# A change to a kernel

A Trainium2 kernel in Tile for eight cores. Each change is traced through the code before it is run; then its result is given, and at the end why.

## The reference

~~~python
import numpy as np
import jax
import jax.numpy as jnp
def _softmax(x, axis=-1):
    return jax.nn.softmax(x, axis=axis)
def _gelu(x):
    return jax.nn.gelu(x, approximate=True)
def _silu(x):
    return jax.nn.silu(x)
def _sigmoid(x):
    return jax.nn.sigmoid(x)
def _layernorm(x, axis=-1, eps=1e-05):
    m = jnp.mean(x, axis=axis, keepdims=True)
    v = jnp.var(x, axis=axis, keepdims=True)
    return (x - m) / jnp.sqrt(v + eps)
def _scatter_add(tgt, idx, src, axis=0):
    return tgt.at[idx].add(src)
def _segment_sum(src, seg, n):
    return jax.ops.segment_sum(src, seg, n)
kernel_name = 'mk_seq_preln_d1_jaxref_r8_90b794'
def setup_float32(seed: int=0):
    np.random.seed(seed)
    _w = jnp.asarray
    def _L0_attn_setup():
        import jax, jax.numpy as jnp
        import numpy as np
        N_HEAD = 16
        PAGE_SIZE = 32
        ROPE_THETA = 10000.0
        def _rope_tables(T, D, dtype):
            inv = 1.0 / ROPE_THETA ** (np.arange(0, D, 2, dtype=np.float32) / D)
            ang = np.outer(np.arange(T, dtype=np.float32), inv)
            return (jnp.asarray(np.cos(ang), dtype), jnp.asarray(np.sin(ang), dtype))
        def _apply_rope(x, cos, sin):
            x1 = x[..., 0::2]
            x2 = x[..., 1::2]
            c = cos[None, :, None, :]
            s = sin[None, :, None, :]
            out = jnp.stack([x1 * c - x2 * s, x1 * s + x2 * c], axis=-1)
            return out.reshape(x.shape)
        key = jax.random.key(0)
        ks = jax.random.split(key, 6)
        B, T, E = (2, 256, 128)
        L = E // 2
        sc = lambda fan: 1.0 / np.sqrt(fan)
        return {'x': jax.random.normal(ks[0], (B, T, E), jnp.float32), 'wq': jax.random.normal(ks[1], (E, E), jnp.float32) * sc(E), 'w_down': jax.random.normal(ks[2], (E, L), jnp.float32) * sc(E), 'wk_up': jax.random.normal(ks[3], (L, E), jnp.float32) * sc(L), 'wv_up': jax.random.normal(ks[4], (L, E), jnp.float32) * sc(L), 'wo': jax.random.normal(ks[5], (E, E), jnp.float32) * sc(E)}
    _L0_attn_in = _L0_attn_setup()
    def _L0_ffn_setup():
        import jax, jax.numpy as jnp
        import numpy as np
        E = 8
        K = 2
        D = 128
        F = 512
        FS = 256
        B, S = (2, 128)
        key = jax.random.key(0)
        ks = jax.random.split(key, 8)
        scale = jnp.float32(0.02)
        return {'x': jax.random.normal(ks[0], (B, S, D), jnp.float32), 'gate_w': jax.random.normal(ks[1], (E, D), jnp.float32) * scale, 'gate_k': jax.random.normal(ks[2], (E, D, F), jnp.float32) * scale, 'up_k': jax.random.normal(ks[3], (E, D, F), jnp.float32) * scale, 'down_k': jax.random.normal(ks[4], (E, F, D), jnp.float32) * scale, 'sh_gate': jax.random.normal(ks[5], (D, FS), jnp.float32) * scale, 'sh_up': jax.random.normal(ks[6], (D, FS), jnp.float32) * scale, 'sh_down': jax.random.normal(ks[7], (FS, D), jnp.float32) * scale}
    _L0_ffn_in = _L0_ffn_setup()
    _d = {'L0_attn_x': _L0_attn_in['x'], 'L0_attn_wq': _L0_attn_in['wq'], 'L0_attn_w_down': _L0_attn_in['w_down'], 'L0_attn_wk_up': _L0_attn_in['wk_up'], 'L0_attn_wv_up': _L0_attn_in['wv_up'], 'L0_attn_wo': _L0_attn_in['wo'], 'L0_ffn_gate_w': _L0_ffn_in['gate_w'], 'L0_ffn_gate_k': _L0_ffn_in['gate_k'], 'L0_ffn_up_k': _L0_ffn_in['up_k'], 'L0_ffn_down_k': _L0_ffn_in['down_k'], 'L0_ffn_sh_gate': _L0_ffn_in['sh_gate'], 'L0_ffn_sh_up': _L0_ffn_in['sh_up'], 'L0_ffn_sh_down': _L0_ffn_in['sh_down']}
    _x0 = _d['L0_attn_x']
    _d['L0_attn_x'] = jax.random.normal(jax.random.fold_in(jax.random.key(0), 1), (4, 1024, 128), dtype=_x0.dtype)
    del _x0
    return _d
def reference_float32(L0_attn_x, L0_attn_wq, L0_attn_w_down, L0_attn_wk_up, L0_attn_wv_up, L0_attn_wo, L0_ffn_gate_w, L0_ffn_gate_k, L0_ffn_up_k, L0_ffn_down_k, L0_ffn_sh_gate, L0_ffn_sh_up, L0_ffn_sh_down):
    def _L0_attn_ref(x, wq, w_down, wk_up, wv_up, wo):
        import jax, jax.numpy as jnp
        import numpy as np
        N_HEAD = 16
        PAGE_SIZE = 32
        ROPE_THETA = 10000.0
        def _rope_tables(T, D, dtype):
            inv = 1.0 / ROPE_THETA ** (np.arange(0, D, 2, dtype=np.float32) / D)
            ang = np.outer(np.arange(T, dtype=np.float32), inv)
            return (jnp.asarray(np.cos(ang), dtype), jnp.asarray(np.sin(ang), dtype))
        def _apply_rope(x, cos, sin):
            x1 = x[..., 0::2]
            x2 = x[..., 1::2]
            c = cos[None, :, None, :]
            s = sin[None, :, None, :]
            out = jnp.stack([x1 * c - x2 * s, x1 * s + x2 * c], axis=-1)
            return out.reshape(x.shape)
        B, T, E = x.shape
        H = N_HEAD
        D = E // H
        q = (x @ wq).reshape(B, T, H, D)
        lat = x @ w_down
        k = (lat @ wk_up).reshape(B, T, H, D)
        v = (lat @ wv_up).reshape(B, T, H, D)
        cos, sin = _rope_tables(T, D, x.dtype)
        q = _apply_rope(q, cos, sin)
        k = _apply_rope(k, cos, sin)
        scale = 1.0 / jnp.sqrt(jnp.asarray(D, x.dtype))
        scores = jnp.einsum('bqhd,bkhd->bhqk', q, k) * scale
        pages = jnp.arange(T) // PAGE_SIZE
        allowed = pages[None, :] <= pages[:, None]
        scores = jnp.where(allowed[None, None], scores, jnp.finfo(scores.dtype).min)
        attn = jax.nn.softmax(scores, axis=-1)
        out = jnp.einsum('bhqk,bkhd->bqhd', attn, v).reshape(B, T, E)
        return out @ wo
    def _L0_ffn_ref(x, gate_w, gate_k, up_k, down_k, sh_gate, sh_up, sh_down):
        import jax, jax.numpy as jnp
        import numpy as np
        E = 8
        K = 2
        D = 128
        F = 512
        FS = 256
        B, S = (2, 128)
        b, s, d = x.shape
        xt = x.reshape(-1, d)
        logits = xt @ gate_w.T
        scores = jax.nn.softmax(logits, axis=-1)
        topk_w, topk_i = jax.lax.top_k(scores, K)
        combine = (jax.nn.one_hot(topk_i, E, dtype=xt.dtype) * topk_w[..., None]).sum(axis=1)
        g = jnp.einsum('nd,edf->enf', xt, gate_k)
        u = jnp.einsum('nd,edf->enf', xt, up_k)
        a = jax.nn.silu(g) * u
        eo = jnp.einsum('enf,efd->end', a, down_k)
        y = jnp.einsum('end,ne->nd', eo, combine)
        shared = jax.nn.silu(xt @ sh_gate) * (xt @ sh_up) @ sh_down
        return (y + shared).reshape(b, s, d)
    x = L0_attn_x
    x = x + _L0_attn_ref(_layernorm(x, axis=-1), L0_attn_wq, L0_attn_w_down, L0_attn_wk_up, L0_attn_wv_up, L0_attn_wo)
    x = x + _L0_ffn_ref(_layernorm(x, axis=-1), L0_ffn_gate_w, L0_ffn_gate_k, L0_ffn_up_k, L0_ffn_down_k, L0_ffn_sh_gate, L0_ffn_sh_up, L0_ffn_sh_down)
    return x
_drawn_inputs = setup_float32
def setup_float32(seed=0):
    import zlib
    import numpy as np
    out = dict(_drawn_inputs(seed))
    spreads = {}
    factors = {'L0_ffn_gate_w': 8.0,
     'L0_ffn_gate_k': 8.0,
     'L0_ffn_up_k': 8.0,
     'L0_ffn_down_k': 8.0,
     'L0_ffn_sh_gate': 6.953,
     'L0_ffn_sh_up': 6.86,
     'L0_ffn_sh_down': 6.874}
    for name, (base, spread) in spreads.items():
        noise = np.random.default_rng([zlib.crc32(name.encode()), seed]).standard_normal(out[name].shape)
        drawn = base * np.exp(spread * noise) if base else spread * noise
        out[name] = jnp.asarray(drawn.astype(out[name].dtype))
    for name, factor in factors.items():
        out[name] = (out[name] * factor).astype(out[name].dtype)
    return out
def setup_inputs():
    return {k: jnp.asarray(v).astype(jnp.bfloat16) for k, v in setup_float32(0).items()}
def reference(**inputs):
    out = reference_float32(**{k: v.astype(jnp.float32) for k, v in inputs.items()})
    return jax.tree.map(lambda v: v.astype(jnp.bfloat16), out)
~~~

## The kernel

This version passes the check below. Parts that the changes do not touch are left out, as marked.

~~~python
import numpy as np
import ml_dtypes
from contextlib import ExitStack
from concourse import mybir, bass
BF = mybir.dt.bfloat16
F32 = mybir.dt.float32
I32 = mybir.dt.int32
ACT = mybir.ActivationFunctionType
ALU = mybir.AluOpType
AX = mybir.AxisListType
B, T, E, H, D = 4, 1024, 128, 16, 8
NE, F, FS = 8, 512, 256
EPS = 1e-5
SCALE = float(1.0 / np.sqrt(D))
SAFE = 70.0
def _guard_tabs():
    e = np.arange(128)
    hb = (e[:, None] // 8 == e[None, :] // 8).astype(np.float32)
    q, key = np.arange(128)[:, None], np.arange(256)[None, :]
    nm = np.where(key // 32 <= q // 16, 0.0, -1e30)
    return np.concatenate([hb, nm, np.ones((128, 1))], axis=1).astype(np.float32)
def input_shard_spec():
    return {"L0_attn_x": (("core_a", "core_b"), None, None)}
def _rope():
    inv = 1.0 / 10000.0 ** (np.arange(0, D, 2, dtype=np.float32) / D)
    ang = np.outer(np.arange(T, dtype=np.float32), inv)
    e = np.arange(E)
    cos = np.cos(ang)[:, (e % D) // 2].T
    sin = np.sin(ang)[:, (e % D) // 2].T * np.where(e % 2 == 0, -1.0, 1.0)[:, None]
    return np.stack([cos, sin], axis=1).astype(ml_dtypes.bfloat16)
def _consts():
    c = np.zeros((128, 320), np.float32)
    c[:, 0:128] = np.eye(128)
    key, q = np.arange(128)[:, None], np.arange(64)[None, :]
    c[:, 128:192] = (key // 32) <= (q // 16)
    c[:, 192:256] = c[:, 128:192]
    for h in range(16):
        c[8 * h:8 * h + 8, 256 + h] = 1.0
    return c.astype(ml_dtypes.bfloat16)
def kernel(tc, ins, outs):
# ... lines 41 to 45 left out
    sg, su, sd = ins["L0_ffn_sh_gate"], ins["L0_ffn_sh_up"], ins["L0_ffn_sh_down"]
# ... lines 47 to 50 left out
    with tc.sbuf_pool(name="w", bufs=1) as W, tc.sbuf_pool(name="wk", bufs=2) as K, \
            tc.psum_pool(name="ps", bufs=1) as PS, ExitStack() as stack:
        PA = stack.enter_context(tc.psum_pool(name="pa", bufs=1))
        def ps2(name, dtype=F32, shape=None):
            return PA.tile(shape or [128, 1024], dtype, tag="s", bufs=2, name=name)
        def psp(name, dtype=F32, shape=None):
            return PA.tile(shape or [128, 512], dtype, tag="p", bufs=1, name=name)
        def pst(name, dtype=F32, shape=None):
            return PS.tile(shape or [128, 512], dtype, tag="t", bufs=1, name=name)
        epst = W.tile([128, 1], F32, name="epst")
        nc.vector.memset(epst[:], EPS)
        zt = W.tile([128, 512], BF, name="zt")
        nc.vector.memset(zt[:], 0.0)
        wsq = W.tile([128, 1], F32, name="wsq")
        s2_pe = nc.tensor.snap((nc.tensor.partition_id() & 1) * 2)
        s2_dv = nc.vector.snap((nc.vector.partition_id() & 1) * 2)
        xt = W.tile([128, 2, 4, E], BF, name="xt")
        xr = x[0].rearrange("(hh p i) e -> hh p (i e)", i=4, hh=2)
        nc.sync.dma_start(out=xt[:, 0].rearrange("p i e -> p (i e)"), in_=xr[0])
        cst = W.tile([128, 320], BF, name="cst")
        nc.scalar.dma_start(out=cst[:], in_=cst_d[:])
        wd_s = W.tile([E, 64], BF, name="wd_s")
        nc.scalar.dma_start(out=wd_s[:], in_=wd[:])
        nc.sync.dma_start(out=xt[:, 1].rearrange("p i e -> p (i e)"), in_=xr[1])
        wkv_s = W.tile([64, 2, E], BF, name="wkv_s")
# ... lines 76 to 78 left out
        wq2 = W.tile([E, 2, E], BF, name="wq2")
        nc.sync.dma_start(out=wq2[:, 0], in_=wq[:])
        ropek = W.tile([128, 2, T], BF, name="ropek")
# ... lines 82 to 84 left out
        wo_s = W.tile([E, E], BF, name="wo_s")
        nc.sync.dma_start(out=wo_s[:], in_=wo[:])
        id32 = W.tile([128, 128], F32, name="id32")
        nc.sync.dma_start(out=id32[:], in_=id32_d[:])
        gtab = W.tile([128, 385], F32, name="gtab")
        nc.sync.dma_start(out=gtab[:], in_=gt_d[:])
        gw_s = W.tile([NE, E], BF, name="gw_s")
        nc.sync.dma_start(out=gw_s[:], in_=gw[:])
        sgu_s = W.tile([E, 2, FS], BF, name="sgu_s")
        nc.sync.dma_start(out=sgu_s[:, 0], in_=sg[:])
        nc.sync.dma_start(out=sgu_s[:, 1], in_=su[:])
        sd_s = W.tile([128, 2, E], BF, name="sd_s")
        nc.sync.dma_start(out=sd_s[:], in_=sd[:].rearrange("(p c) d -> p c d", c=2))
        gk_s = W.tile([E, NE, F], BF, name="gk_s")
        uk_s = W.tile([E, NE, F], BF, name="uk_s")
        dk_s = W.tile([128, NE, 4, E], BF, name="dk_s")
# ... lines 101 to 104 left out
        ident = cst[:, 0:128]
        dmask = cst[:, 128:256]
        hm = W.tile([128, H], F32, name="hm")
        nc.gpsimd.tensor_copy(out=hm[:], in_=cst[:, 256:272])
        va = W.tile([128, 8, H, 9], BF, name="va")
# ... lines 110 to 114 left out
        wdv = W.tile([128, 1], BF, name="wdv")
        nc.vector.tensor_copy(out=wdv[:], in_=zt[:, bass.ds(s2_dv, 1)])
        def swap_pairs(eng, dst, src):
            d3 = dst.rearrange("k (n two) -> k n two", two=2)
            s3 = src.rearrange("k (n two) -> k n two", two=2)
            for a in range(2):
                if eng is nc.scalar:
                    eng.copy(out=d3[:, :, a], in_=s3[:, :, 1 - a])
                else:
                    eng.tensor_copy(out=d3[:, :, a], in_=s3[:, :, 1 - a])
        swap_pairs(nc.gpsimd, wq2[:, 1], wq2[:, 0])
        mv = W.tile([128, 2, 4, 2], F32, name="mv")
        rs = W.tile([128, 2, 4], F32, name="rs")
        xn = W.tile([128, 2, 4, E], BF, name="xn")
        xnT = W.tile([E, 256, 4], BF, name="xnT")
        xnf = xnT[:].rearrange("e p i -> e (p i)")
        wex = W.tile([128, 1], F32, name="wex")
        st = W.tile([128, 2, 4, 6], F32, name="st")
        def bn_stats(hh, i):
            nc.vector.bn_stats(out=st[:, hh, i], in_=xt[:, hh, i])
        def bn_aggr(hh):
            for i in range(4):
                nc.vector.bn_aggr(out=mv[:, hh, i], in_=st[:, hh, i])
        nb1 = W.tile([128, 2], F32, name="nb1")
        def ln1_norm(hh, rsc, ps, evac, mid=None):
            xh = xnf[:, 512 * hh:512 * hh + 512].rearrange("e (p i) -> e p i", i=4)
            pts = []
            for i in range(4):
                if hh == 1 and i < 2:
                    nc.scalar.activation(xn[:, hh, i], xt[:, hh, i], ACT.Identity, scale=rsc[:, i:i + 1], bias=nb1[:, i:i + 1])
                    continue
                nc.vector.tensor_scalar(out=xn[:, hh, i], in0=xt[:, hh, i], scalar1=mv[:, hh, i, 0:1], scalar2=rsc[:, i:i + 1],
                                        op0=ALU.subtract, op1=ALU.mult)
            if mid:
                mid()
            for g in range(2):
                pt = ps[g]("pt", BF, [128, 1024])
                ptv = pt[:, 0:256].rearrange("e (i p) -> e i p", i=2)
                for i in range(2):
                    nc.tensor.transpose(ptv[:, i], xn[:, hh, 2 * g + i], ident)
                if evac[g] is nc.scalar:
                    nc.scalar.copy(out=xh[:, :, 2 * g:2 * g + 2], in_=ptv.rearrange("e i p -> e p i"))
                else:
                    nc.vector.tensor_copy(out=xh[:, :, 2 * g:2 * g + 2], in_=ptv.rearrange("e i p -> e p i"))
        def ln1_second_norm():
            ln1_norm(1, rs[:, 1], (psp, psp), (nc.vector, nc.vector))
        qm = W.tile([128, 2, H, 256], BF, name="qm")
        qT = W.tile([128, 512], BF, name="qT")
        kT = W.tile([128, T], BF, name="kT")
        def proj_q_mm(hf, ps):
            q_ps = ps("q_ps")
            for a in range(2):
                nc.tensor.matmul(q_ps[:, 256 * a:256 * a + 256], lhsT=wq2[:, a],
                                 rhs=xnT[:, 128 * hf:128 * hf + 128, bass.ds(s2_pe, 2)], start=True, stop=True)
            return q_ps
        def proj_q_mult(hf, q_ps):
            tmp = K.tile([128, 2, 256], BF, name="rtmp")
            nc.vector.tensor_tensor(out=tmp[:].rearrange("e a (r j) -> e a r j", j=2),
                                    in0=q_ps[:, 0:512].rearrange("e (a r j) -> e a r j", a=2, j=2),
                                    in1=ropeq[:, :, 128 * hf:128 * hf + 128, bass.ds(s2_dv, 2)], op=ALU.mult)
            return tmp
        def proj_q_add(hf, tmp):
            nc.vector.tensor_tensor(out=qT[:, 256 * hf:256 * hf + 256], in0=tmp[:, 0], in1=tmp[:, 1], op=ALU.add)
        def proj_q(hf, ps):
            proj_q_add(hf, proj_q_mult(hf, proj_q_mm(hf, ps)))
        def mask_q(hf, h, eng):
            dst, src, sc = qm[:, hf, h], qT[:, 256 * hf:256 * hf + 256], hm[:, h:h + 1]
            if eng is nc.scalar:
                nc.scalar.activation(dst, src, ACT.Copy, scale=sc)
            else:
                eng.tensor_scalar_mul(dst, src, sc)
        def proj_k_mm(lo, n, ps):
            k_ps = ps("k_ps")
            for a in range(2):
                nc.tensor.matmul(k_ps[:, n * a:n * a + n], lhsT=wk2[:, a], rhs=xnf[:, lo:lo + n], start=True, stop=True)
            return k_ps
        def proj_k_mult(lo, n, k_ps):
            tmp = K.tile([128, 2, n], BF, name=f"rtmp{n}")
            nc.vector.tensor_tensor(out=tmp[:], in0=k_ps[:, 0:2 * n].rearrange("e (a n) -> e a n", a=2),
                                    in1=ropek[:, :, lo:lo + n], op=ALU.mult)
            return tmp
        def proj_k_add(lo, n, tmp):
            nc.vector.tensor_tensor(out=kT[:, lo:lo + n], in0=tmp[:, 0], in1=tmp[:, 1], op=ALU.add)
        def proj_k(lo, n, ps):
            proj_k_add(lo, n, proj_k_mult(lo, n, proj_k_mm(lo, n, ps)))
        def proj_v(c, ps):
            v_ps = ps("v_ps")
            for t in (2 * c, 2 * c + 1):
                nc.tensor.matmul(v_ps[:, 128 * (t % 2):128 * (t % 2) + 128], lhsT=xnf[:, 128 * t:128 * t + 128], rhs=wvc[:],
                                 start=True, stop=True)
            nc.vector.tensor_copy(out=va[:, 2 * c:2 * c + 2, :, 0:8],
                                  in_=v_ps[:, 0:256].rearrange("k (t h d) -> k t h d", t=2, d=8))
        last_pe = [None]
        def after_last(gen):
            with tc.issue_after(last_pe[0].ins):
                return next(gen, None)
        def emit_scores(hf, o_ps, pieces):
            s_ps = ps2("s_ps")
            off = 0
            locs = []
            for (pair, t) in pieces:
                q0 = max(0, 64 * t - 256 * hf)
                n = 256 - q0
                for b in range(2):
                    nc.tensor.matmul(s_ps[:, 512 * b + off:512 * b + off + n], lhsT=kT[:, 128 * t:128 * t + 128],
                                     rhs=qm[:, hf, 2 * pair + b, q0:256], start=True, stop=True)
                locs.append((pair, t, off, q0, n))
                off += n
            p_sb = K.tile([128, 2, 512], BF, name="p_sb", bufs=6)
            nc.scalar.activation(p_sb[:, :, 0:off], s_ps[:].rearrange("k (b n) -> k b n", b=2)[:, :, 0:off], ACT.Exp, scale=SCALE)
            def mask():
                dst = [(o, n) for (pair, t, o, q0, n) in locs if t >= 4 * hf]
                if dst:
                    if len(dst) == 4:
                        pd = p_sb[:].rearrange("k b (c n) -> k b c n", n=256)[:, :, :, 0:128]
                        md = dmask
                    else:
                        step = dst[1][0] - dst[0][0]
                        assert all(o == step * k for k, (o, n) in enumerate(dst))
                        pd = p_sb[:].rearrange("k b (c n) -> k b c n", n=step)[:, :, 0:len(dst), 0:64]
                        md = dmask[:, 0:64]
                    sh = [128, 2, pd.shape[2], pd.shape[3]]
                    nc.vector.tensor_tensor(out=pd, in0=pd, in1=md.unsqueeze(1).unsqueeze(1).to_broadcast(sh), op=ALU.mult)
            def av():
                todo = []
                for (pair, t, o, q0, n) in locs:
                    for b in range(2):
                        for m in range(2):
                            c0 = 128 * m - q0
                            if c0 <= -128:
                                continue
                            lo = max(c0, 0)
                            todo.append((lo - c0, m, 2 * pair + b, b, o + lo, t))
                todo.sort(key=lambda z: -z[0])
                for (p0, m, h, b, lo, t) in todo:
                    last_pe[0] = nc.tensor.matmul(o_ps[p0:128, 144 * m + 9 * h:144 * m + 9 * h + 9], lhsT=p_sb[:, b, lo:lo + 128 - p0],
                                     rhs=va[:, t, h], start=False, stop=False, skip_group_check=True)
            def finish():
                mask()
                av()
            finish.mask, finish.av = mask, av
            return finish
        def o_tile(name):
            o_ps = PS.tile([128, 512], F32, tag="y", bufs=1, name=name)
            nc.tensor.matmul(o_ps[:, 0:288], lhsT=zt[:, 0:128], rhs=zt[:, 0:288], start=True, stop=False, skip_group_check=True)
            return o_ps
        gT = W.tile([E, NE], F32, name="gT")
        x2bs, xcs = {}, {}
        top2 = W.tile([128, 2, 8], F32, name="top2")
        nc.gpsimd.memset(top2[:], 3e38)
        mhalf = W.tile([128, 2], F32, name="mhalf")
        nc.gpsimd.memset(mhalf[:], -0.5)
        memo = {}
        def wt(shape, dtype, name):
            if name not in memo:
                memo[name] = W.tile(shape, dtype, name=name)
            return memo[name]
        def transition(hf, o_ps, mk_y, redo=False):
            cpy = (lambda o, i: nc.scalar.copy(out=o, in_=i)) if hf else (lambda o, i: nc.vector.tensor_copy(out=o, in_=i))
            an = wt([128, 2, H, D], BF, name=f"an{hf}")
            if not redo:
                ov = o_ps[:, 0:288].rearrange("p (m h n) -> p m h n", m=2, n=9)
                rden = wt([128, 2, H], F32, name=f"rden{hf}")
                for m in range(2):
                    nc.vector.reciprocal(rden[:, m], ov[:, m, :, 8])
                for m in range(2):
                    nc.vector.tensor_tensor(out=an[:, m], in0=ov[:, m, :, 0:8], in1=rden[:, m].unsqueeze(2).to_broadcast([128, H, D]), op=ALU.mult)
            yield
            aT_ps = pst("aT_ps", BF, [128, 1024])
            for m in range(2):
                nc.tensor.transpose(aT_ps[:, 128 * m:128 * m + 128], an[:, m].rearrange("p h d -> p (h d)"), ident)
# ... lines 286 to 363 left out
            dg = wt([128, 2, NE, 128], BF, name=f"dg{hf}")
            def diag(g, j, eng=nc.gpsimd):
                eng.tensor_tensor(out=dg[:, j, 4 * g:4 * g + 4], in0=ident.unsqueeze(1).to_broadcast([128, 4, 128]),
                                  in1=cw[:, j, 4 * g:4 * g + 4].unsqueeze(2).to_broadcast([128, 4, 128]), op=ALU.mult)
# ... lines 368 to 385 left out
        class Pair:
            def __init__(self, y_ps, ws, x2, ux, split):
                self.y, self.ws, self.x2, self.ux, self.split = y_ps, ws, x2, ux, split
                self.sl = K.tile([128, 512], BF, name="sl", bufs=3)
                self.a = K.tile([128, 512], BF, name="a", bufs=4)
            def tile(self, name):
                return PF.tile([128, 512], F32, tag="f", bufs=5, name=name)
            def mm(self, ps, k, w, rhs):
                nc.tensor.matmul(ps[:, 256 * k:256 * k + 256], lhsT=w, rhs=rhs, start=True, stop=True)
            def first(self):
                self.p0 = self.tile("f0")
                (g0, u0, _), (g1, u1, _) = self.ws
                self.mm(self.p0, 0, g0, self.x2)
                self.mm(self.p0, 1, *((u0, self.ux) if self.split else (g1, self.x2)))
            def second(self):
                self.p1 = self.tile("f1")
                (g0, u0, _), (g1, u1, _) = self.ws
                self.mm(self.p1, 0, *((g1, self.x2) if self.split else (u0, self.ux)))
                self.mm(self.p1, 1, u1, self.ux)
            def silu(self):
                if self.split:
                    for k, ps in enumerate((self.p0, self.p1)):
                        nc.scalar.activation(self.sl[:, 256 * k:256 * k + 256], ps[:, 0:256], ACT.Silu)
                else:
                    nc.scalar.activation(self.sl[:], self.p0[:], ACT.Silu)
            def mult(self):
                if self.split:
                    for k, ps in enumerate((self.p0, self.p1)):
                        c = slice(256 * k, 256 * k + 256)
                        nc.vector.tensor_tensor(out=self.a[:, c], in0=ps[:, 256:512], in1=self.sl[:, c], op=ALU.mult)
                else:
                    nc.vector.tensor_tensor(out=self.a[:], in0=self.p1[:], in1=self.sl[:], op=ALU.mult)
            def down(self, k):
                for j in range(2):
                    nc.tensor.matmul(self.y[:, 128 * j:128 * j + 128], lhsT=self.a[:, 256 * k + 128 * j:256 * k + 128 * j + 128],
                                     rhs=self.ws[k][2], start=False, stop=False, skip_group_check=True)
# ... lines 422 to 424 left out
        NB = 2 + 4 * NE
        LAG = 6
        def pair(hf, p):
            x2b, xc = x2bs[hf], xcs[hf]
            if p == 0:
                return Pair(ys[hf], [(sgv[:, 0, c], sgv[:, 1, c], sd_s[:, c]) for c in range(2)], x2b[:], x2b[:], False)
            n, c0 = divmod(2 * p - 2, 4)
            ws = [(gkv[:, n, c], ukv[:, n, c], dk_s[:, n, c]) for c in (c0, c0 + 1)]
            return Pair(ys[hf], ws, x2b[:], xc[:, n], hf == 1 and 2 * p + 2 == NB)
        def ffn(hook):
            ps = []
            for i in range(2 * NB + LAG):
                p, k = divmod(i, 2)
                if p < NB:
                    if k == 0:
                        ps.append(pair(p // (NB // 2), p % (NB // 2)))
                        ps[p].first()
                    else:
                        ps[p].second()
                if k == 0 and 0 <= p - 1 < NB:
                    ps[p - 1].silu()
                if k == 1 and 0 <= p - 1 < NB:
                    ps[p - 1].mult()
                if i >= LAG:
                    ps[(i - LAG) // 2].down(k)
                if i in (NB + LAG + 2, 2 * NB + LAG - 1):
                    send(i // NB - 1, ys[i // NB - 1])
                hook(i)
        ovw = out[:].rearrange("b (hf p s j) e -> hf p b (s j e)", hf=2, p=128, s=2)
        def send(hf, y_ps):
            mine = W.tile([128, 256], BF, name=f"mine{hf}")
            every = W.tile([128, 8, 256], BF, name=f"every{hf}")
            nc.vector.tensor_copy(out=mine[:], in_=y_ps[:, 0:256])
            with tc.collective(replica_groups=[list(range(8))], shared_outs=[every[:]], sems=1) as cc:
                (recv,) = cc.sems
                cc.remote_dma_broadcast_einops(every[:], mine[:], remote_sem=recv, repeat="R p f -> S p R f")
                cc.wait_inc(recv, 16, acquire=[every[:]])
            ev = every[:].rearrange("p (b s) f -> p b (s f)", s=2)
            for b in range(2):
                eng = nc.scalar if (hf == 1 and b == 1) else nc.sync
                eng.dma_start(out=ovw[hf][:, 2 * b:2 * b + 2], in_=ev[:, 2 * b:2 * b + 2])
        def masks(hf, lo, hi, eng=nc.vector):
            for h in range(lo, hi):
                mask_q(hf, h, eng)
        oB = PS.tile([128, 512], F32, tag="o", bufs=1, name="oB")
        with tc.manual_schedule(engines={mybir.EngineType.PE, mybir.EngineType.DVE, mybir.EngineType.Activation}):
            for i in range(4):
                bn_stats(0, i)
            bn_aggr(0)
            for i in range(3):
                bn_stats(1, i)
            wdT_ps = ps2("wdT_ps", BF, [128, 2048])
            nc.tensor.transpose(wdT_ps[0:64, 0:128], wd_s[:], ident)
            wdT = W.tile([64, E], BF, name="wdT")
            sd = W.tile([128, 2, 4], F32, name="sd")
            nc.scalar.copy(out=wdT[:], in_=wdT_ps[0:64, 0:128])
            nc.scalar.activation(sd[:, 0], mv[:, 0, :, 1], ACT.Sqrt, bias=epst[:])
            wc_ps = ps2("wc_ps")
            nc.tensor.matmul(wc_ps[:, 0:256], lhsT=wdT[:], rhs=wkv_s[:].rearrange("l a e -> l (a e)"), start=True, stop=True)
            nc.tensor.matmul(oB[:, 0:288], lhsT=zt[:, 0:128], rhs=zt[:, 0:288], start=True, stop=False, skip_group_check=True)
            nc.vector.reciprocal(rs[:, 0], sd[:, 0])
            wk2 = W.tile([E, 2, E], BF, name="wk2")
            wvc = W.tile([E, E], BF, name="wvc")
            nc.scalar.copy(out=wk2[:, 0], in_=wc_ps[:, 0:128])
            swap_pairs(nc.scalar, wk2[:, 1], wc_ps[:, 0:128])
            nc.scalar.copy(out=wvc[:], in_=wc_ps[:, 128:256])
            def mid():
                bn_stats(1, 3)
                bn_aggr(1)
            ln1_norm(0, rs[:, 0], (psp, pst), (nc.scalar, nc.vector), mid)
            nc.scalar.activation(sd[:, 1], mv[:, 1, :, 1], ACT.Sqrt, bias=epst[:])
            nc.scalar.activation(wex[:], sd[:, 1, 0:1], ACT.Exp, scale=-1.0)
            nc.vector.reciprocal(rs[:, 1], sd[:, 1])
            nc.vector.scalar_tensor_tensor(out=nb1[:], in0=mv[:, 1, 0:2, 0], scalar=-1.0, in1=rs[:, 1, 0:2], op0=ALU.mult, op1=ALU.mult)
            q_ps = proj_q_mm(0, ps2)
            k_ps = proj_k_mm(0, 128, ps2)
            qt = proj_q_mult(0, q_ps)
            kt = proj_k_mult(0, 128, k_ps)
            proj_q_add(0, qt)
            proj_k_add(0, 128, kt)
            masks(0, 0, 3)
            masks(0, 3, 4, nc.scalar)
            masks(0, 10, 12, nc.gpsimd)
            masks(0, 12, 16, nc.gpsimd)
            fin = []
            tiles = [[(0, 0), (1, 0)], [(2, 0), (3, 0)], [(0, 2), (1, 2), (4, 0)], [(2, 2), (3, 2), (5, 0)],
                     [(4, 2), (5, 2), (6, 0)], [(6, 2), (7, 2), (7, 0)]]
            tiles += [[(2 * g, 3), (2 * g, 1), (2 * g + 1, 3), (2 * g + 1, 1)] for g in range(4)]
            def sc(i):
                fin.append(emit_scores(0, oB, tiles[i]))
            sc(0)
            masks(0, 4, 8)
            proj_k(128, 256, psp)
            sc(1)
            proj_v(0, pst)
            masks(0, 8, 10)
        sc(2)
        fin[0]()
        proj_v(1, psp)
        ln1_second_norm()
        sc(3)
        fin[1]()
        sc(4)
        fin[2]()
        proj_k(384, 128, psp)
        sc(5)
        fin[3]()
        sc(6)
        fin[4]()
        sc(7)
        fin[5]()
        proj_q(1, psp)
        for p in (3, 5, 7):
            masks(1, 2 * p, 2 * p + 2, nc.gpsimd)
        sc(8)
        fin[6]()
        masks(1, 0, 2)
        sc(9)
        fin[7]()
        masks(1, 2, 4)
        fin[8]()
        fin[9]()
        for p in (2, 4, 6):
            masks(1, 2 * p, 2 * p + 2)
        gT_ps = pst("gT_ps", BF, [128, 1024])
        nc.tensor.transpose(gT_ps[:, 0:NE], gw_s[:], ident[0:NE, 0:NE])
        nc.vector.tensor_copy(out=gT[:], in_=gT_ps[:, 0:NE])
        ys = {}
        def mk_y(hf, tag):
            def f():
                if hf not in ys:
                    ys[hf] = PS.tile([128, 512], F32, tag=tag, bufs=1, name=f"y{hf}")
                return ys[hf]
            return f
        mxq = W.tile([128, 1], F32, name="mxq")
        mxk = W.tile([128, 2], F32, name="mxk")
        gfl = W.tile([128, 2], F32, name="gfl")
        cnt = W.tile([1, 1], I32, name="cnt")
        def absmax(dst, src):
            nc.vector.tensor_reduce(out=dst, in_=src, axis=AX.X, op=ALU.max, apply_absolute_value=True)
        def guard_bound():
            absmax(mxk[:, 1:2], kT[:, 512:1024])
            nc.vector.tensor_tensor(out=mxk[:, 0:1], in0=mxk[:, 0:1], in1=mxk[:, 1:2], op=ALU.max)
            nc.vector.tensor_tensor(out=gfl[:, 0:1], in0=mxk[:, 0:1], in1=mxq[:], op=ALU.mult)
            yield
            b_ps = psp("b_ps")
            nc.tensor.matmul(b_ps[:, 0:1], lhsT=gtab[:, 0:128], rhs=gfl[:, 0:1], start=True, stop=True)
            nc.vector.tensor_scalar(out=gfl[:, 1:2], in0=b_ps[:, 0:1], scalar1=SCALE, scalar2=SAFE, op0=ALU.mult, op1=ALU.is_le)
            yield
            c_ps = psp("c_ps")
            nc.tensor.matmul(c_ps[0:1, 0:1], lhsT=gfl[:, 1:2], rhs=gtab[:, 384:385], start=True, stop=True)
            nc.vector.tensor_copy(out=cnt[:], in_=c_ps[0:1, 0:1])
        def safe_head(h):
            o_ps = psp("so_ps")
            sv = K.tile([128, 1024], F32, name="sv", bufs=1)
            sp = K.tile([128, 1024], BF, name="sp", bufs=1)
            pT = K.tile([128, 1024], BF, name="pT", bufs=1)
            mx = K.tile([128, 4], F32, name="smx", bufs=1)
            rd = K.tile([128, 4], F32, name="srd", bufs=1)
            for u in range(4):
# ... lines 585 to 595 left out
                nc.vector.tensor_scalar_mul(mx[:, u:u + 1], mx[:, u:u + 1], -SCALE)
                nc.scalar.activation(sp[:, 0:nk], sv[:, 0:nk], ACT.Exp, scale=SCALE, bias=mx[:, u:u + 1])
                pT_ps = ps2("pT_ps", BF, [128, 2048])
                for t in range(nk // 128):
                    nc.tensor.transpose(pT_ps[:, 128 * t:128 * t + 128], sp[:, 128 * t:128 * t + 128], ident)
                nc.vector.tensor_copy(out=pT[:, 0:nk], in_=pT_ps[:, 0:nk])
                for t in range(nk // 128):
                    nc.tensor.matmul(o_ps[:, 9 * u:9 * u + 9], lhsT=pT[:, 128 * t:128 * t + 128], rhs=va[:, t, bass.ds(h, 1)],
                                     start=(t == 0), stop=(t == nk // 128 - 1))
            ov = o_ps[:, 0:36].rearrange("p (u n) -> p u n", n=9)
            nc.vector.reciprocal(rd[:], ov[:, :, 8])
            for u in range(2):
                nc.vector.tensor_scalar_mul(memo["an0"][:, u, bass.ds(h, 1)], ov[:, u:u + 1, 0:8], rd[:, u:u + 1])
            oav = oA[:, 0:288].rearrange("p (m h n) -> p m h n", m=2, n=9)
            for m in range(2):
                nc.vector.tensor_copy(out=oav[:, m, bass.ds(h, 1)], in_=ov[:, 2 + m:3 + m])
        engs = mybir.ALL_ENGINES
        trB = transition(0, oB, mk_y(0, "o"))
        gb = guard_bound()
        oA = o_tile("oA")
        tiles = [[(p, 0), (p, 1)] for p in range(8)] + [[(p, 2), (p, 3)] for p in range(6)]
        tiles += [[(2 * g, 4), (2 * g + 1, 4)] for g in range(2)]
        tiles += [[(2 * g, 6), (2 * g + 1, 6), (4 + g, 4)] for g in range(4)]
        tiles += [[(2 * g, 7), (2 * g, 5), (2 * g + 1, 7), (2 * g + 1, 5)] for g in range(4)]
        tiles += [[(p, 2), (p, 3)] for p in range(6, 8)]
        fin = []
        stepsB = (2, 3, 4, 4, 5, 7, 9, 10, 11, 12, 13, 14, 15, 19, 20, 21, 22, 23, 24, 25, 26)
        with tc.manual_schedule(engines={mybir.EngineType.PE, mybir.EngineType.DVE, mybir.EngineType.Activation}):
            for i in range(len(tiles) + 3):
                if i < len(tiles):
                    fin.append(emit_scores(1, oA, tiles[i]))
                if 0 <= i - 2 < len(tiles):
                    fin[i - 2].mask()
                if i == len(tiles):
                    wps = psp("wps")
                if i >= len(tiles):
                    nc.tensor.matmul(wps[:], lhsT=zt[:, 0:128], rhs=zt[:], start=True, stop=True)
                if 0 <= i - 3:
                    fin[i - 3].av()
                if i in (6, 12):
                    proj_k(768 if i == 12 else 512, 256, psp)
                if i in (8, 14):
                    proj_v(3 if i == 14 else 2, psp)
                if i == 8:
                    absmax(mxk[:, 0:1], kT[:, 0:512])
                if i == 16:
                    absmax(mxq[:], qT[:])
                if i in (17, 19, 21):
                    next(gb, None)
                for _ in range(stepsB.count(i)):
                    next(trB, None)
            nok = nc.values_load(cnt[:], engines=engs, min_val=0, max_val=128)
        with tc.If(nok < 128, preferred_fallthrough_block=True):
            with tc.For_i(0, H, hint_engines=()) as h:
                safe_head(h)
            for _ in transition(0, None, mk_y(0, "o"), redo=True):
                pass
        stack.close()
        PF = stack.enter_context(tc.psum_pool(name="pf", bufs=1, reuse_waits="tile"))
        trA = transition(1, oA, mk_y(1, "y"))
        stepsA = (0, 2, 4, 6, 9, 15, 17, 18, 20, 23, 24, 26, 28, 30, 31, 32, 34, 38, 40, 46, 48, 54, 56)
        def hook(i):
            for _ in range(stepsA.count(i)):
                next(trA, None)
        with tc.manual_schedule(engines={mybir.EngineType.PE, mybir.EngineType.DVE, mybir.EngineType.Activation}):
            ffn(hook)
~~~

## The check

Each version is built for the chip and then run in the instruction-level simulator with its race detector on. The run must end, and the outputs must be finite and agree with the reference within bounds. A version can fail by a data race, a semaphore race, a deadlock, NaN or inf, wrong values, a read of memory that it has not written, or a refusal by the build. The simulator fills memory that was never written with NaN and refuses most reads of bytes that still belong to an earlier tile. Tile gives a tile its slot at its first write; tiles of one tag take their slots in the order in which the code first writes them, while other ready work may be reordered; a deadlock over slots is found when the kernel is built. The race detector takes semaphore waits and drains, with what follows from them, as order. Queue order serves between TensorE's matmuls and transposes, except in the row-tile case below; on another engine it does not order a compute instruction's write after an earlier compute instruction's read, whatever the distance. It also counts as data races, when nothing orders them, two engines on one PSUM bank and 32-partition quadrant, reads included; two matmuls from different row tiles of one tiling mode into one bank and quadrant; and two Pool instructions in which different Q7 cores both read or both write the same 16 partitions, the cores being counted from each operand's start partition. A wait on an engine's compute instruction covers its earlier compute instructions. Most reads of SBUF or PSUM bytes last written under another tensor's name are refused, padding included.

## Change 1, to the kernel above

~~~diff
--- before.py
+++ after.py
@@ -136,28 +136,25 @@
             for i in range(4):
                 nc.vector.bn_aggr(out=mv[:, hh, i], in_=st[:, hh, i])
         nb1 = W.tile([128, 2], F32, name="nb1")
-        def ln1_norm(hh, rsc, ps, evac, mid=None):
-            xh = xnf[:, 512 * hh:512 * hh + 512].rearrange("e (p i) -> e p i", i=4)
-            pts = []
-            for i in range(4):
-                if hh == 1 and i < 2:
-                    nc.scalar.activation(xn[:, hh, i], xt[:, hh, i], ACT.Identity, scale=rsc[:, i:i + 1], bias=nb1[:, i:i + 1])
-                    continue
-                nc.vector.tensor_scalar(out=xn[:, hh, i], in0=xt[:, hh, i], scalar1=mv[:, hh, i, 0:1], scalar2=rsc[:, i:i + 1],
-                                        op0=ALU.subtract, op1=ALU.mult)
-            if mid:
-                mid()
-            for g in range(2):
-                pt = ps[g]("pt", BF, [128, 1024])
-                ptv = pt[:, 0:256].rearrange("e (i p) -> e i p", i=2)
-                for i in range(2):
-                    nc.tensor.transpose(ptv[:, i], xn[:, hh, 2 * g + i], ident)
-                if evac[g] is nc.scalar:
-                    nc.scalar.copy(out=xh[:, :, 2 * g:2 * g + 2], in_=ptv.rearrange("e i p -> e p i"))
-                else:
-                    nc.vector.tensor_copy(out=xh[:, :, 2 * g:2 * g + 2], in_=ptv.rearrange("e i p -> e p i"))
-        def ln1_second_norm():
-            ln1_norm(1, rs[:, 1], (psp, psp), (nc.vector, nc.vector))
+        def ln1_norm(hh, i, eng):
+            rsc = rs[:, hh, i:i + 1]
+            if eng is nc.scalar:
+                eng.activation(xn[:, hh, i], xt[:, hh, i], ACT.Identity, scale=rsc, bias=nb1[:, i:i + 1])
+            else:
+                eng.tensor_scalar(out=xn[:, hh, i], in0=xt[:, hh, i], scalar1=mv[:, hh, i, 0:1], scalar2=rsc,
+                                  op0=ALU.subtract, op1=ALU.mult)
+        def ln1_transpose(hh, g, ps):
+            pt = ps("pt", BF, [128, 1024])
+            ptv = pt[:, 0:256].rearrange("e (i p) -> e i p", i=2)
+            for i in range(2):
+                nc.tensor.transpose(ptv[:, i], xn[:, hh, 2 * g + i], ident)
+            return ptv
+        def ln1_evac(hh, g, ptv, eng):
+            xh = xnf[:, 512 * hh:512 * hh + 512].rearrange("e (p i) -> e p i", i=4)[:, :, 2 * g:2 * g + 2]
+            if eng is nc.scalar:
+                eng.copy(out=xh, in_=ptv.rearrange("e i p -> e p i"))
+            else:
+                eng.tensor_copy(out=xh, in_=ptv.rearrange("e i p -> e p i"))
         qm = W.tile([128, 2, H, 256], BF, name="qm")
         qT = W.tile([128, 512], BF, name="qT")
         kT = W.tile([128, T], BF, name="kT")
@@ -254,10 +251,6 @@
                 av()
             finish.mask, finish.av = mask, av
             return finish
-        def o_tile(name):
-            o_ps = PS.tile([128, 512], F32, tag="y", bufs=1, name=name)
-            nc.tensor.matmul(o_ps[:, 0:288], lhsT=zt[:, 0:128], rhs=zt[:, 0:288], start=True, stop=False, skip_group_check=True)
-            return o_ps
         gT = W.tile([E, NE], F32, name="gT")
         x2bs, xcs = {}, {}
         top2 = W.tile([128, 2, 8], F32, name="top2")
@@ -464,10 +457,16 @@
                 eng = nc.scalar if (hf == 1 and b == 1) else nc.sync
                 eng.dma_start(out=ovw[hf][:, 2 * b:2 * b + 2], in_=ev[:, 2 * b:2 * b + 2])
         def masks(hf, lo, hi, eng=nc.vector):
+            if eng is nc.gpsimd:
+                sh = [128, hi - lo, 256]
+                eng.tensor_tensor(out=qm[:, hf, lo:hi], in0=qT[:, 256 * hf:256 * hf + 256].unsqueeze(1).to_broadcast(sh),
+                                  in1=cst[:, 256 + lo:256 + hi].unsqueeze(2).to_broadcast(sh), op=ALU.mult)
+                return
             for h in range(lo, hi):
                 mask_q(hf, h, eng)
+        MANUAL = {mybir.EngineType.PE, mybir.EngineType.DVE, mybir.EngineType.Activation}
         oB = PS.tile([128, 512], F32, tag="o", bufs=1, name="oB")
-        with tc.manual_schedule(engines={mybir.EngineType.PE, mybir.EngineType.DVE, mybir.EngineType.Activation}):
+        with tc.manual_schedule(engines=MANUAL):
             for i in range(4):
                 bn_stats(0, i)
             bn_aggr(0)
@@ -477,8 +476,8 @@
             nc.tensor.transpose(wdT_ps[0:64, 0:128], wd_s[:], ident)
             wdT = W.tile([64, E], BF, name="wdT")
             sd = W.tile([128, 2, 4], F32, name="sd")
+            nc.scalar.activation(sd[:, 0], mv[:, 0, :, 1], ACT.Sqrt, bias=epst[:])
             nc.scalar.copy(out=wdT[:], in_=wdT_ps[0:64, 0:128])
-            nc.scalar.activation(sd[:, 0], mv[:, 0, :, 1], ACT.Sqrt, bias=epst[:])
             wc_ps = ps2("wc_ps")
             nc.tensor.matmul(wc_ps[:, 0:256], lhsT=wdT[:], rhs=wkv_s[:].rearrange("l a e -> l (a e)"), start=True, stop=True)
             nc.tensor.matmul(oB[:, 0:288], lhsT=zt[:, 0:128], rhs=zt[:, 0:288], start=True, stop=False, skip_group_check=True)
@@ -487,11 +486,16 @@
             wvc = W.tile([E, E], BF, name="wvc")
             nc.scalar.copy(out=wk2[:, 0], in_=wc_ps[:, 0:128])
             swap_pairs(nc.scalar, wk2[:, 1], wc_ps[:, 0:128])
+            for i in range(3):
+                ln1_norm(0, i, nc.vector)
+            ln1_norm(0, 3, nc.gpsimd)
+            pt0 = ln1_transpose(0, 0, psp)
+            pt1 = ln1_transpose(0, 1, pst)
+            ln1_evac(0, 0, pt0, nc.scalar)
+            bn_stats(1, 3)
+            ln1_evac(0, 1, pt1, nc.vector)
+            bn_aggr(1)
             nc.scalar.copy(out=wvc[:], in_=wc_ps[:, 128:256])
-            def mid():
-                bn_stats(1, 3)
-                bn_aggr(1)
-            ln1_norm(0, rs[:, 0], (psp, pst), (nc.scalar, nc.vector), mid)
             nc.scalar.activation(sd[:, 1], mv[:, 1, :, 1], ACT.Sqrt, bias=epst[:])
             nc.scalar.activation(wex[:], sd[:, 1, 0:1], ACT.Exp, scale=-1.0)
             nc.vector.reciprocal(rs[:, 1], sd[:, 1])
@@ -502,53 +506,12 @@
             kt = proj_k_mult(0, 128, k_ps)
             proj_q_add(0, qt)
             proj_k_add(0, 128, kt)
+            ln1_norm(1, 0, nc.scalar)
             masks(0, 0, 3)
             masks(0, 3, 4, nc.scalar)
-            masks(0, 10, 12, nc.gpsimd)
-            masks(0, 12, 16, nc.gpsimd)
-            fin = []
-            tiles = [[(0, 0), (1, 0)], [(2, 0), (3, 0)], [(0, 2), (1, 2), (4, 0)], [(2, 2), (3, 2), (5, 0)],
-                     [(4, 2), (5, 2), (6, 0)], [(6, 2), (7, 2), (7, 0)]]
-            tiles += [[(2 * g, 3), (2 * g, 1), (2 * g + 1, 3), (2 * g + 1, 1)] for g in range(4)]
-            def sc(i):
-                fin.append(emit_scores(0, oB, tiles[i]))
-            sc(0)
-            masks(0, 4, 8)
-            proj_k(128, 256, psp)
-            sc(1)
-            proj_v(0, pst)
-            masks(0, 8, 10)
-        sc(2)
-        fin[0]()
-        proj_v(1, psp)
-        ln1_second_norm()
-        sc(3)
-        fin[1]()
-        sc(4)
-        fin[2]()
-        proj_k(384, 128, psp)
-        sc(5)
-        fin[3]()
-        sc(6)
-        fin[4]()
-        sc(7)
-        fin[5]()
-        proj_q(1, psp)
-        for p in (3, 5, 7):
-            masks(1, 2 * p, 2 * p + 2, nc.gpsimd)
-        sc(8)
-        fin[6]()
-        masks(1, 0, 2)
-        sc(9)
-        fin[7]()
-        masks(1, 2, 4)
-        fin[8]()
-        fin[9]()
-        for p in (2, 4, 6):
-            masks(1, 2 * p, 2 * p + 2)
-        gT_ps = pst("gT_ps", BF, [128, 1024])
-        nc.tensor.transpose(gT_ps[:, 0:NE], gw_s[:], ident[0:NE, 0:NE])
-        nc.vector.tensor_copy(out=gT[:], in_=gT_ps[:, 0:NE])
+            ln1_norm(1, 1, nc.scalar)
+            masks(0, 12, 14, nc.gpsimd)
+            masks(0, 14, 16, nc.gpsimd)
         ys = {}
         def mk_y(hf, tag):
             def f():
@@ -612,38 +575,79 @@
         engs = mybir.ALL_ENGINES
         trB = transition(0, oB, mk_y(0, "o"))
         gb = guard_bound()
-        oA = o_tile("oA")
-        tiles = [[(p, 0), (p, 1)] for p in range(8)] + [[(p, 2), (p, 3)] for p in range(6)]
-        tiles += [[(2 * g, 4), (2 * g + 1, 4)] for g in range(2)]
-        tiles += [[(2 * g, 6), (2 * g + 1, 6), (4 + g, 4)] for g in range(4)]
-        tiles += [[(2 * g, 7), (2 * g, 5), (2 * g + 1, 7), (2 * g + 1, 5)] for g in range(4)]
-        tiles += [[(p, 2), (p, 3)] for p in range(6, 8)]
+        oA = PS.tile([128, 512], F32, tag="y", bufs=1, name="oA")
+        tiles = [(0, oB, [(2 * g, 0), (2 * g + 1, 0)]) for g in range(4)]
+        tiles += [(0, oB, [(4 * g + k, 2) for k in range(4)]) for g in range(2)]
+        tiles += [(0, oB, [(2 * g, 3), (2 * g, 1), (2 * g + 1, 3), (2 * g + 1, 1)]) for g in range(4)]
+        NT0 = len(tiles)
+        tiles += [(1, oA, [(p, 0), (p, 1)]) for p in range(8)] + [(1, oA, [(p, 2), (p, 3)]) for p in range(6)]
+        tiles += [(1, oA, [(2 * g, 4), (2 * g + 1, 4)]) for g in range(2)]
+        tiles += [(1, oA, [(2 * g, 6), (2 * g + 1, 6), (4 + g, 4)]) for g in range(4)]
+        tiles += [(1, oA, [(2 * g, 7), (2 * g, 5), (2 * g + 1, 7), (2 * g + 1, 5)]) for g in range(4)]
+        tiles += [(1, oA, [(p, 2), (p, 3)]) for p in range(6, 8)]
+        NT = len(tiles)
         fin = []
         stepsB = (2, 3, 4, 4, 5, 7, 9, 10, 11, 12, 13, 14, 15, 19, 20, 21, 22, 23, 24, 25, 26)
-        with tc.manual_schedule(engines={mybir.EngineType.PE, mybir.EngineType.DVE, mybir.EngineType.Activation}):
-            for i in range(len(tiles) + 3):
-                if i < len(tiles):
-                    fin.append(emit_scores(1, oA, tiles[i]))
-                if 0 <= i - 2 < len(tiles):
-                    fin[i - 2].mask()
-                if i == len(tiles):
+        def hook0(g):
+            if g == 0:
+                masks(0, 4, 8)
+            if g == 1:
+                masks(0, 8, 12)
+                proj_k(128, 256, psp)
+            if g == 2:
+                proj_v(0, pst)
+            if g == 3:
+                proj_v(1, psp)
+            if g == 4:
+                proj_k(384, 128, psp)
+            if g == 5:
+                ln1_norm(1, 2, nc.vector)
+                ln1_norm(1, 3, nc.vector)
+            if g == 6:
+                memo["pt0"] = ln1_transpose(1, 0, psp)
+                memo["pt1"] = ln1_transpose(1, 1, pst)
+                ln1_evac(1, 0, memo["pt0"], nc.vector)
+            if g == 7:
+                ln1_evac(1, 1, memo["pt1"], nc.vector)
+                proj_q(1, psp)
+                for p in (3, 5, 7):
+                    masks(1, 2 * p, 2 * p + 2, nc.gpsimd)
+            if g == 8:
+                masks(1, 0, 2)
+            if g == 9:
+                masks(1, 2, 4)
+                gT_ps = pst("gT_ps", BF, [128, 1024])
+                nc.tensor.transpose(gT_ps[:, 0:NE], gw_s[:], ident[0:NE, 0:NE])
+                nc.vector.tensor_copy(out=gT[:], in_=gT_ps[:, 0:NE])
+                nc.tensor.matmul(oA[:, 0:288], lhsT=zt[:, 0:128], rhs=zt[:, 0:288], start=True, stop=False, skip_group_check=True)
+        def hook1(i):
+            if i in (0, 1, 2):
+                masks(1, 4 * i + 4, 4 * i + 6)
+            if i in (6, 12):
+                proj_k(768 if i == 12 else 512, 256, psp)
+            if i in (8, 14):
+                proj_v(3 if i == 14 else 2, psp)
+            if i == 8:
+                absmax(mxk[:, 0:1], kT[:, 0:512])
+            if i == 16:
+                absmax(mxq[:], qT[:])
+            if i in (17, 19, 21):
+                next(gb, None)
+            for _ in range(stepsB.count(i)):
+                next(trB, None)
+        with tc.manual_schedule(engines=MANUAL):
+            for g in range(NT + 3):
+                if g < NT:
+                    fin.append(emit_scores(*tiles[g]))
+                if 0 <= g - 2 < NT:
+                    fin[g - 2].mask()
+                if g == NT:
                     wps = psp("wps")
-                if i >= len(tiles):
+                if g >= NT:
                     nc.tensor.matmul(wps[:], lhsT=zt[:, 0:128], rhs=zt[:], start=True, stop=True)
-                if 0 <= i - 3:
-                    fin[i - 3].av()
-                if i in (6, 12):
-                    proj_k(768 if i == 12 else 512, 256, psp)
-                if i in (8, 14):
-                    proj_v(3 if i == 14 else 2, psp)
-                if i == 8:
-                    absmax(mxk[:, 0:1], kT[:, 0:512])
-                if i == 16:
-                    absmax(mxq[:], qT[:])
-                if i in (17, 19, 21):
-                    next(gb, None)
-                for _ in range(stepsB.count(i)):
-                    next(trB, None)
+                if 0 <= g - 3:
+                    fin[g - 3].av()
+                hook0(g) if g < NT0 else hook1(g - NT0)
             nok = nc.values_load(cnt[:], engines=engs, min_val=0, max_val=128)
         with tc.If(nok < 128, preferred_fallthrough_block=True):
             with tc.For_i(0, H, hint_engines=()) as h:
@@ -657,5 +661,5 @@
         def hook(i):
             for _ in range(stepsA.count(i)):
                 next(trA, None)
-        with tc.manual_schedule(engines={mybir.EngineType.PE, mybir.EngineType.DVE, mybir.EngineType.Activation}):
+        with tc.manual_schedule(engines=MANUAL):
             ffn(hook)
~~~

### Trace

1. The hunks, in order.
 - `ln1_norm` is split into `ln1_norm(hh, i, eng)`, `ln1_transpose` (tags "p"/"t") and `ln1_evac`. Buffers: xn, xnT, rs, mv, nb1.
 - `o_tile` is removed. It allocated "y" and opened it with a zero matmul.
 - `masks` on Pool becomes one broadcast `tensor_tensor` into `qm` from `qT` and `cst[:, 256+lo:256+hi]`. `MANUAL` is named.
 - The Sqrt into `sd[:, 0]` moves ahead of the `wdT` copy.
 - Half-0 normalisation is spread out, with row 3 on Pool. The `wvc` copy moves after the evacuations.
 - The half-0 score loop and its neighbours are removed. `ln1_norm(1, 0/1, nc.scalar)` moves up, and Pool masks now cover heads 12-15.
 - One list `tiles` of (hf, o_ps, pieces) with `hook0`/`hook1` replaces both loops. Half 0 gets four t=0 tiles, two t=2 tiles of four pieces, and four t=3/t=1 tiles.
 - The last hunk only substitutes `MANUAL`.

2. Normalisation of half 0. `nc.vector.reciprocal(rs[:, 0], sd[:, 0])` precedes the four `ln1_norm(0, ...)`. Rows 0-2 run on DVE and row 3 on Pool; all operands of row 3 are SBUF (`xt`, `mv`, `rs`, `xn`), so the rule that GpSimd cannot touch PSUM is met. Its two pointer scalars are both F32. The transposes of rows 2 and 3 read `xn[:, 0, 2..3]`, and the Pool write reaches PE through Tile's tracked dependency.

3. PSUM slots in the prologue. "s" has two slots: `wdT_ps`, `wc_ps`, `q_ps`, `k_ps`. `k_ps` takes the slot of `wc_ps` and must await the later `wvc` copy. Can that close a cycle? ACT reaches `wvc` after `ln1_evac(0, 0, pt0, nc.scalar)`, which needs only `pt0`'s transposes, and these precede `k_ps` on PE. DVE evacuates `pt1` without needing anything of `k_ps`. The chain runs forward only.

4. Half-1 statistics. `bn_stats(1, 3)` and `bn_aggr(1)` precede the Sqrt into `sd[:, 1]`. `rs[:, 1]` and `nb1` are written before `ln1_norm(1, 0, nc.scalar)` reads them. Rows 2 and 3 are written at g=5 on DVE, and the transposes follow at g=6.

5. Pool masks. `in1=cst[:, 256 + lo:256 + hi]` reaches column 271, within 320, and those columns are the one-hot head columns `c[8*h:8*h+8, 256+h]` loaded by DMA. The product equals `qT * hm`. The output is `qm[:, hf, lo:hi]` of [128, hi-lo, 256], matching `sh`. Start partitions are all 0, so each Q7 core keeps its own 16 partitions.

6. Head coverage, half 0. DVE writes heads 0-2, ACT 3, hook g=0 4-7, hook g=1 8-11, Pool 12-15. Tiles g=0..3 read heads 0-3, 4-7, 8-11, 12-15, each after its writer in the code. Half 1: Pool writes 6, 7, 10, 11, 14, 15 at g=7, hooks g=8 and g=9 write 0-3, and `hook1` i=0, 1, 2 writes 4-5, 8-9, 12-13. Tile i=2 reads 4-5, i=4 reads 8-9, i=6 reads 12-13. Every read has an earlier writer.

7. K and V ahead of use. kT[128:384] is written at g=1 and t=2 is first scored at g=4. kT[384:512] is written at g=4 and t=3 is scored at g=6. `av` of tile 0 runs at g=3, after `proj_v(0)` at g=2. `av` of tile 4 (t=2) runs at g=7, after `proj_v(1)` at g=3. At half 1, t=4 begins at i=14, after `proj_k(512, ...)` at i=6, and t=6 begins at i=16, after i=12.

8. oA and oB. oA's opening matmul with `start=True` sits in `hook0(9)`; its first `av` is tile 10 at g=13. oB's last `av` is tile 9 at g=12, and `trB` takes its first step in `hook1(2)` of that same g, after the `av`. Both accumulators are opened first and read only when complete. The body of `transition` is partly left out; nothing is concluded from the omitted lines.

9. The "p"/"t" slots in the hooks. At g=6 `pt0` takes "p" and `pt1` takes "t". `pt0` is evacuated at g=6 and `pt1` at g=7, before `proj_q(1, psp)`; `gT_ps` uses "t" at g=9. PE, DVE and ACT follow that same order, so a slot's release never waits on its successor.

10. Layout of the new tiles in `emit_scores`, hf=0.
 - g=0: t=0, q0=0, n=256, offsets 0 and 256, total 512.
 - g=4: pieces (0,2), (1,2), (2,2), (3,2). q0 = 64*2 = 128, n = 128, offsets 0, 128, 256, 384, total 512. This fits.
 - g=6: t=3 has q0=192, n=64; t=1 has q0=64, n=192. Offsets are 0, 64, 256, 320, total 512.

11. Does `mask()` handle each layout? At hf=0 every piece satisfies `t >= 4 * hf`, so `dst` holds all of them.
 - g=0: `len(dst)` is 2, step 256, columns 0:64 of each 256 block. Each piece's first 64 columns are its diagonal, as required.
 - g=6: `len(dst) == 4` selects `rearrange("k b (c n) -> k b c n", n=256)[:, :, :, 0:128]` with `md = dmask`, two copies of the 64-wide mask. Columns 0:64 are t=3's diagonal and 64:128 are t=1's. Correct.
 - g=4: `len(dst)` is again 4, so the same branch runs. It masks columns 0:128 and 256:384. The diagonals lie at 0:64, 128:192, 256:320 and 384:448.

12. What that does at g=4. Piece 0 (pair 0) has its diagonal masked, but its columns 64:128, queries 192..255, which may see all keys of t=2, are multiplied by the triangular page mask and lose allowed keys. Piece 1 (pair 1), columns 128:192, is left unmasked, so queries 128..191 attend to later pages. Pieces 2 and 3 repeat this, and g=5 repeats it for pairs 4-7. The `else` branch, with step 128, would match this layout, but `if len(dst) == 4` takes precedence. The old list had three `dst` entries for its t=2 tiles (two of t=2 and one of t=0), so it entered the `else` branch. No hunk touches `mask`.

13. Could the error vanish downstream? `av` multiplies `p_sb` by `va` including the column read as `ov[:, m, :, 8]`, so numerator and denominator both use the wrong weights and stay consistent and finite. The first page of queries 128..191 should see 288 keys; the odd pairs see 384, so 96 of 384 leak in. Queries 192..255 of even pairs lose up to 96 allowed keys. The safe path runs only when `nok < 128`, that is when the score bound fails; it is not the ordinary route. The changed attention passes through `wo`, the second normalisation and an expert layer whose weights are scaled by 8, and it can change a top-2 choice. A quarter of each core's rows is affected in every head, well beyond rounding.

14. Weighing. Slots, heads, K/V readiness, accumulator openings and Pool operands all close. The one fault is certain on every schedule: the t=2 tiles meet the four-entry mask branch built for the 64/192 layout. It raises no refusal, race or NaN. The forecast is a run that ends with finite but wrong values; the remaining doubt is how wide the bounds are.

Verdict before the run: it gives wrong values (chance of passing: 5 in 100).

### Result

The version gave wrong values.

~~~text
AssertionError: relative error 3.193412e-02 > 2e-2
assert 0.031934121024737916 < 0.02
~~~

## Trying a fix

Step 12 found it: the message's relative error 3.193412e-02 against 2e-2 is finite and fits the misplaced mask of tiles g=4 and g=5. Selecting the `dmask` branch also by the second offset, 64, keeps the regrouped tiles and cures both.

~~~diff
--- before.py
+++ after.py
@@ -223,5 +223,5 @@
                 dst = [(o, n) for (pair, t, o, q0, n) in locs if t >= 4 * hf]
                 if dst:
-                    if len(dst) == 4:
+                    if len(dst) == 4 and dst[1][0] == 64:
                         pd = p_sb[:].rearrange("k b (c n) -> k b c n", n=256)[:, :, :, 0:128]
                         md = dmask
~~~

Offsets 0, 128, 256, 384 now give step 128, satisfy the assert and mask columns 0:64 of four blocks in each bank. The t=3/t=1 and t=7/t=5 tiles have second offset 64 and keep their branch; tiles with two or three entries are unchanged. The output view is [128, 2, 4, 64], and no buffer is added. A second value fault behind the first is the remaining risk, though the slot and head orders recount well. Chance of passing: 90 in 100.

The patched version passed the check.

The run confirms that the value fault is gone and that no fault lay behind it for this check; it was not run on a chip. The patch cures the fault: it adds no order and gives up no part of the change. Its test names the offset 64, so a later four-piece layout must still suit one of the two branches. The printed tiles show no other place to mend.

## Why change 1 failed

The rule that decides the case is the code's own layout arithmetic: a mask view must follow each piece's offset and width, and four entries in `dst` do not fix them. In the starting kernel the t=2 tiles had three entries, so the `else` branch took its step from `dst[1][0] - dst[0][0]`, which was 128. A chip would compute the same wrong mask (not run); no checker rule is involved.

The trace in hindsight. The forecast was right, for the right cause; steps 11 and 12 decided it. One count in step 13 is false: "A quarter of each core's rows is affected in every head". Each head has one wrongly masked block of 64 query columns out of 512: columns 192..255 in even pairs, 128..191 in odd pairs. The page mask is all ones in the last 16 columns of such a block, so 48 of the 64 change, and step 12 overstates the harm for that last page too. Even the union over heads is 96 of 512 columns, under a quarter. The result settles the doubt about the width of the bounds: the error is about 1.6 times the limit. The patched version's pass bears out that no second fault failed this check. The deciding steps rested on no left-out line.

To carry over. When a change regroups score pieces into tiles, recompute each piece's offset and width and follow them into any mask branch chosen by the number of pieces alone, since equal counts can carry different layouts.
